# Attention output projection: quarter-unit scheduling, last-block ordering with kept weight tiles, and per-row-block final stores

A Trainium2 kernel in raw Bass for eight cores, reviewed for correctness before it was run.

## The reference

~~~python
import numpy as np
import jax
import jax.numpy as jnp
def _softmax(x, axis=-1):
    return jax.nn.softmax(x, axis=axis)
def _gelu(x):
    return jax.nn.gelu(x, approximate=True)
def _silu(x):
    return jax.nn.silu(x)
def _sigmoid(x):
    return jax.nn.sigmoid(x)
def _layernorm(x, axis=-1, eps=1e-5):
    m = jnp.mean(x, axis=axis, keepdims=True)
    v = jnp.var(x, axis=axis, keepdims=True)
    return (x - m) / jnp.sqrt(v + eps)
def _scatter_add(tgt, idx, src, axis=0):
    return tgt.at[idx].add(src)
def _segment_sum(src, seg, n):
    return jax.ops.segment_sum(src, seg, n)
kernel_name = 'mk_prb_d1_jaxref_2048_974eb0'
def setup_inputs(seed: int = 0):
    np.random.seed(seed)
    _w = jnp.asarray
    def _L0_attn_setup():
        import jax, jax.numpy as jnp
        import numpy as np
        NUM_HEADS = 16
        WINDOW = 128
        PERSIST = 16
        key = jax.random.key(seed)
        ks = jax.random.split(key, 6)
        B, S, D, L = (2, 2048, 2048, 512)
        sd = 1.0 / np.sqrt(D)
        sl = 1.0 / np.sqrt(L)
        return {'x': jax.random.normal(ks[0], (B, S, D), dtype=jnp.float32), 'Wq': jax.random.normal(ks[1], (D, D), dtype=jnp.float32) * sd, 'Wkv': jax.random.normal(ks[2], (D, L), dtype=jnp.float32) * sd, 'Wk': jax.random.normal(ks[3], (L, D), dtype=jnp.float32) * sl, 'Wv': jax.random.normal(ks[4], (L, D), dtype=jnp.float32) * sl, 'Wo': jax.random.normal(ks[5], (D, D), dtype=jnp.float32) * sd}
    _L0_attn_in = _L0_attn_setup()
    def _L0_ffn_setup():
        import jax, jax.numpy as jnp
        import numpy as np
        B, S, D, DFF = (4, 4096, 2048, 8192)
        CAPACITY_FACTOR = 0.5
        K = int(CAPACITY_FACTOR * S)
        key = jax.random.key(seed)
        ks = jax.random.split(key, 5)
        hidden_states = jax.random.normal(ks[0], (B, S, D), dtype=jnp.float32)
        router_weight = jax.random.normal(ks[1], (D,), dtype=jnp.float32) * 0.02
        router_bias = jnp.zeros((1,), dtype=jnp.float32)
        w1 = jax.random.normal(ks[2], (D, DFF), dtype=jnp.float32) * (1.0 / np.sqrt(D))
        b1 = jnp.zeros((DFF,), dtype=jnp.float32)
        w2 = jax.random.normal(ks[3], (DFF, D), dtype=jnp.float32) * (1.0 / np.sqrt(DFF))
        b2 = jnp.zeros((D,), dtype=jnp.float32)
        return {'hidden_states': hidden_states, 'router_weight': router_weight, 'router_bias': router_bias, 'w1': w1, 'b1': b1, 'w2': w2, 'b2': b2}
    _L0_ffn_in = _L0_ffn_setup()
    _d = {
        "L0_attn_x": _L0_attn_in["x"],
        "L0_attn_Wq": _L0_attn_in["Wq"],
        "L0_attn_Wkv": _L0_attn_in["Wkv"],
        "L0_attn_Wk": _L0_attn_in["Wk"],
        "L0_attn_Wv": _L0_attn_in["Wv"],
        "L0_attn_Wo": _L0_attn_in["Wo"],
        "L0_ffn_router_weight": _L0_ffn_in["router_weight"],
        "L0_ffn_router_bias": _L0_ffn_in["router_bias"],
        "L0_ffn_w1": _L0_ffn_in["w1"],
        "L0_ffn_b1": _L0_ffn_in["b1"],
        "L0_ffn_w2": _L0_ffn_in["w2"],
        "L0_ffn_b2": _L0_ffn_in["b2"],
    }
    _x0 = _d["L0_attn_x"]
    _d["L0_attn_x"] = jax.random.normal(jax.random.fold_in(jax.random.key(seed), 1), (16, 2048, 2048), dtype=_x0.dtype)
    del _x0
    return _d
def reference(L0_attn_x, L0_attn_Wq, L0_attn_Wkv, L0_attn_Wk, L0_attn_Wv, L0_attn_Wo, L0_ffn_router_weight, L0_ffn_router_bias, L0_ffn_w1, L0_ffn_b1, L0_ffn_w2, L0_ffn_b2):
    def _L0_attn_ref(x, Wq, Wkv, Wk, Wv, Wo):
        import jax, jax.numpy as jnp
        import numpy as np
        NUM_HEADS = 16
        WINDOW = 128
        PERSIST = 16
        B, S, D = x.shape
        H = NUM_HEADS
        hd = D // H
        scale = hd ** (-0.5)
        q = (x @ Wq).reshape(B, S, H, hd)
        kv_latent = x @ Wkv
        k = (kv_latent @ Wk).reshape(B, S, H, hd)
        v = (kv_latent @ Wv).reshape(B, S, H, hd)
        qi = jnp.arange(S)[:, None]
        ki = jnp.arange(S)[None, :]
        mask = (ki <= qi) & ((qi - ki < WINDOW) | (ki < PERSIST))
        scores = jnp.einsum('bqhd,bkhd->bhqk', q, k) * scale
        scores = jnp.where(mask[None, None], scores, jnp.finfo(scores.dtype).min)
        attn = jax.nn.softmax(scores, axis=-1)
        out = jnp.einsum('bhqk,bkhd->bqhd', attn, v).reshape(B, S, D)
        return out @ Wo
    def _L0_ffn_ref(hidden_states, router_weight, router_bias, w1, b1, w2, b2):
        import jax, jax.numpy as jnp
        import numpy as np
        B, S, D, DFF = (4, 4096, 2048, 8192)
        CAPACITY_FACTOR = 0.5
        K = int(CAPACITY_FACTOR * S)
        b, s, d = hidden_states.shape
        scores = jnp.einsum('bsd,d->bs', hidden_states, router_weight) + router_bias[0]
        top_scores, indices = jax.lax.top_k(scores, K)
        weights = jax.nn.sigmoid(top_scores)
        selected = jnp.take_along_axis(hidden_states, indices[:, :, None], axis=1)
        h = jax.nn.gelu(jnp.einsum('bkd,df->bkf', selected, w1) + b1)
        processed = jnp.einsum('bkf,fd->bkd', h, w2) + b2
        weighted = processed * weights[:, :, None]
        flat = hidden_states.reshape(b * s, d)
        flat_idx = (indices + jnp.arange(b)[:, None] * s).reshape(-1)
        out = flat.at[flat_idx].add(weighted.reshape(b * K, d))
        return out.reshape(b, s, d)
    x = L0_attn_x
    xn = _layernorm(x, axis=-1)
    x = x + _L0_attn_ref(xn, L0_attn_Wq, L0_attn_Wkv, L0_attn_Wk, L0_attn_Wv, L0_attn_Wo) + _L0_ffn_ref(xn, L0_ffn_router_weight, L0_ffn_router_bias, L0_ffn_w1, L0_ffn_b1, L0_ffn_w2, L0_ffn_b2)
    return x
~~~

## The kernel before

This version passed the check below.

Parts that the change does not touch are left out, as marked.

~~~python
import numpy as np
import ml_dtypes
import concourse.bass as bass
import concourse.mybir as mybir
from concourse.bass_utils import run_bass_kernel_spmd
F32 = mybir.dt.float32
BF16 = mybir.dt.bfloat16
AF = mybir.ActivationFunctionType
ALU = mybir.AluOpType
AX = mybir.AxisListType
BF = ml_dtypes.bfloat16
NCORES = 8
BPC = 2
S = 2048
Dm = 2048
DFF = 8192
L = 512
H = 16
HD = 128
PER = 16
BLK = 512
NB = BPC * S // BLK
BPB = S // BLK
NS = BLK // 128
NIT = NS * H
N_IT = NB * NIT
FB = 1024
NFB = BPC * S // FB
FS = FB // 128
SCALE = float(1.0 / np.sqrt(HD))
NEGBIG = -1.0e30
EPS = 1e-5
RT = 10
KS = 6
RB = 6
KC = 128 + PER
KW = KC + 128
GH = 4
T_WKV, T_WQ, T_WK, T_WV, T_WO, T_W1, T_W2 = 0, 4, 20, 24, 28, 44, 108
N_TILES = 172
N_FT = N_TILES - T_W1
def _build_masks():
    m = np.full((3, 128, KW), NEGBIG, dtype=np.float32)
    r = np.arange(128)[:, None]
    j = np.arange(128)[None, :]
    m[:, :, KC:][:, j <= r] = 0.0
    m[1, :, :128][(j < PER) | (j > r)] = 0.0
    m[2, :, :128][j > r] = 0.0
    m[2, :, 128:KC] = 0.0
    return m.astype(BF)
class Plan:
    def __init__(self):
        self.units = []
        self.index = {}
        self.ring = []
        self.ring_end = []
        self.first_tile = {}
        self.parts = {}
        self.nslots = {}
        self.evac = []
        self.n_evac = {"V": 0, "A": 0}
        for key in [("rw",), ("b1",), ("rb",)] + [("b2", j) for j in range(4)]:
            self.unit(key, "A")
        for u in range(4):
            self.transposes(0, u)
        for fb in range(NFB):
            self.ffn(fb)
        self.ffn_units = len(self.units)
        for p in range(-1, NB + 1):
            self.period(p)
        self.slots = [(p, l) for p in range(-1, NB + 1) for l in range(self.nslots[p])]
        self.base = [(m, sl, pr) for m in range(NB - 1) for sl in range(4) for pr in range(2)]
        self.base += [(NB - 1, sl, pr) for pr in range(2) for sl in range(4)]
    def tiles(self, ids):
        n = len(self.ring)
        self.ring += ids
        self.ring_end += [None] * len(ids)
        return n
    def unit(self, key, engine, n=None):
        g = len(self.units)
        self.units.append(key)
        self.index[key] = g
        self.first_tile[g] = n
        self.n_evac[engine] += 1
        self.evac.append((engine, self.n_evac[engine]))
        return g
    def transposes(self, fb, u):
        self.unit(("tr", fb, u, 0), "V")
        self.unit(("tr", fb, u, 1), "A" if fb == 0 else "V")
    def ffn(self, fb):
        for q in range(4):
            for g in range(4):
                n = self.tiles([T_W1 + (q * 4 + g) * 4 + r for r in range(4)])
                first = q == 0 and g == 0
                order = [(jj, half) for jj in range(4) for half in range(2)]
                if first:
                    order = [(jj, half) for half in range(2) for jj in range(4)]
                for jj, half in order:
                    if fb == 0 and first and (jj, half) == (0, 1):
                        for u in range(4, FS):
                            self.transposes(0, u)
                    self.unit(("f1", fb, q, g * 4 + jj, half), "A", n)
                self.ring_end[n:n + 4] = [len(self.units)] * 4
                if q == 0 and g == 1:
                    self.unit(("gate", fb, 0), "A")
                    self.unit(("gate", fb, 1), "A")
            for sl in range(4):
                n = self.tiles([T_W2 + (q * 4 + sl) * 4 + r for r in range(4)])
                for s in range(FS):
                    self.unit(("f2", fb, q, sl, s), "V", n)
                    i = sl * FS + s
                    if q == 3 and fb + 1 < NFB and i % 3 == 2 and i // 3 < FS:
                        self.transposes(fb + 1, i // 3)
                self.ring_end[n:n + 4] = [len(self.units)] * 4
    def period(self, p):
        todo = []
        def whole(key, engine, n):
            todo.append((self.unit(key, engine, n), 0, 1))
        def halves(key, engine, n):
            g = self.unit(key, engine, n)
            todo.append((g, 0, 2))
            todo.append((g, 1, 2))
        def out(m, subs):
            for sl in range(4):
                n = self.tiles([T_WO + sl * 4 + r for r in range(4)])
                for s in subs:
                    halves(("wo", m, sl, s), "V", n)
                self.ring_end[n:n + 4] = [len(self.units)] * 4
        if 1 <= p < NB:
            out(p - 1, range(NS))
        if p + 1 < NB:
            n = self.tiles([T_WKV + r for r in range(4)])
            for j in range(4):
                halves(("kvl", p + 1, j), "A", n)
            self.ring_end[n:n + 4] = [len(self.units)] * 4
            for g in range(4):
                n = self.tiles([T_WQ + g * 4 + r for r in range(4)])
                for j in range(4):
                    halves(("q", p + 1, g * 4 + j), "V", n)
                self.ring_end[n:n + 4] = [len(self.units)] * 4
            for t in range(4):
                n = self.tiles([T_WK + t])
                for j in range(4):
                    whole(("k", p + 1, t * 4 + j), "A", n)
                self.ring_end[n] = len(self.units)
            for t in range(4):
                n = self.tiles([T_WV + t])
                for s in range(NS):
                    whole(("v", p + 1, t, s), "V", n)
                self.ring_end[n] = len(self.units)
        if p == NB - 1:
            out(p, (0, 1))
        if p == NB:
            out(p - 1, (2, 3))
        cost = {"wo": 8, "kvl": 8, "q": 8, "k": 4, "v": 4}
        if 0 <= p < NB:
            total = sum(cost[self.units[g][0]] for g, _, _ in todo)
            self.nslots[p] = NIT
            done = 0
            for part in todo:
                key = self.units[part[0]]
                c = cost[key[0]]
                first = 2 * H + 5 if key[:2] == ("wo", p) else 0
                l = max(first, min(NIT - 1, int((done + c / 2) * NIT / total)))
                self.parts.setdefault((p, l), []).append(part)
                done += c
        else:
            first = 0 if p < 0 else 4
            l = first - 1
            for part in todo:
                if part[1] == 0:
                    l += 1
                self.parts.setdefault((p, l), []).append(part)
            self.nslots[p] = l + 2
    def finished(self, slot):
        return [g for g, part, of in self.parts.get(slot, []) if part == of - 1]
    def evacuated(self, key):
        return self.evac[self.index[key]]
def build():
    nc = bass.Bass("TRN2", target_bir_lowering=False)
    P = Plan()
    U = P.index
    x_d = nc.dram_tensor("x", [BPC, S, Dm], F32, kind="ExternalInput").ap()
    wq_d = nc.dram_tensor("wq", [Dm, Dm], F32, kind="ExternalInput").ap()
    wkv_d = nc.dram_tensor("wkv", [Dm, L], F32, kind="ExternalInput").ap()
    wk_d = nc.dram_tensor("wk", [L, Dm], F32, kind="ExternalInput").ap()
    wv_d = nc.dram_tensor("wv", [L, Dm], F32, kind="ExternalInput").ap()
    wo_d = nc.dram_tensor("wo", [Dm, Dm], F32, kind="ExternalInput").ap()
    rw_d = nc.dram_tensor("rw", [Dm], F32, kind="ExternalInput").ap()
    rb_d = nc.dram_tensor("rb", [1], F32, kind="ExternalInput").ap()
    w1_d = nc.dram_tensor("w1", [Dm, DFF], F32, kind="ExternalInput").ap()
    b1_d = nc.dram_tensor("b1", [DFF], F32, kind="ExternalInput").ap()
    w2_d = nc.dram_tensor("w2", [DFF, Dm], F32, kind="ExternalInput").ap()
    b2_d = nc.dram_tensor("b2", [Dm], F32, kind="ExternalInput").ap()
    y_d = nc.dram_tensor("y", [BPC, S, Dm], F32, kind="ExternalOutput").ap()
    wt_d = nc.dram_tensor("wt", [N_TILES, 128, 4, 512], BF16).ap()
    xnT_d = nc.dram_tensor("xnT_d", [NB, 128, 16, BLK], BF16).ap()
    acc_d = nc.dram_tensor("acc_d", [NFB, 4, 128, FS, 512], F32).ap()
# ... lines 199 to 201 left out
    def tile_source(t):
# ... lines 203 to 206 left out
        elif t < T_WV:
            w, r, c = wk_d, 0, t - T_WK
        elif t < T_WO:
            w, r, c = wv_d, 0, t - T_WV
        elif t < T_W1:
            w, r, c = wo_d, (t - T_WO) % 4, (t - T_WO) // 4
        elif t < T_W2:
            w, r, c = w1_d, (t - T_W1) % 4, (t - T_W1) // 4
        else:
            q, rest = (t - T_W2) // 16, (t - T_W2) % 16
            w, r, c = w2_d, q * 4 + rest % 4, rest // 4
        return w[r * 512:(r + 1) * 512,
                 c * 512:(c + 1) * 512].rearrange("(c p) n -> p c n", p=128)
    _BASE = 16512
# ... lines 221 to 232 left out
    b2bc = A("b2bc", [128, 4, 512], BF16, o + 3072)
    s0c = A("s0c", [128, NB * NS], F32, o + 7168)
    s1c = A("s1c", [128, NB * NS], F32, o + 7296)
    rstd = A("rstd", [128, NB * NS], F32, o + 7424)
    vareps = A("vareps", [128, NB * NS], F32, o + 7552)
    mhalf = A("mhalf", [128, 1], F32, o + 7680)
    tgate = A("tgate", [128, NB * NS], F32, o + 7712)
    gcol = A("gcol", [128, NB * NS], F32, o + 7840)
    bnst = [A("bnst%d" % j, [128, 24], F32, o + 7968 + 96 * j) for j in range(2)]
    mvar = [A("mvar%d" % j, [128, 2], F32, o + 8160 + 32 * j) for j in range(2)]
# ... lines 243 to 253 left out
    hT = A("hT", [128, 16, FB], BF16, o_hT)
    xnT2 = A("xnT2", [128, 2, 16, BLK], BF16, o_xnT)
    xln = [A("xln%d" % j, [128, Dm], F32, o_ln + 8192 * j) for j in range(2)]
    xn = [A("xn%d" % j, [128, 16, 128], BF16, o_ln + 16384 + 4096 * j) for j in range(2)]
    xn0 = [A("xn0_%d" % j, [128, 16, 128], BF16, o_ln + 4096 * j) for j in range(6)]
    b2stage = A("b2stage", [1, Dm], BF16, o_hT + 28672)
    qT = [A("qT0", [128, H, BLK], BF16, o_ln), A("qT1", [128, H, BLK], BF16, o_acc)]
    vper = [A("vper%d" % j, [128, Dm], BF16, o_ln + 16384 + 4096 * j) for j in range(2)]
    vbuf = A("vbuf", [128, KS, Dm], BF16, o_acc + 16384)
    base = [A("base%d" % j, [128, 2, 512], F32, o_acc + 40960 + 4096 * j)
            for j in range(RB)]
    kbuf = A("kbuf", [128, H, KS, KC], BF16, o_hT)
    kvlatT = A("kvlatT", [128, 4, BLK], BF16, o_hT + 27648)
    kper = [A("kper%d" % j, [128, H, PER], BF16, o_hT + 31744 + 512 * j) for j in range(2)]
    xnT = [A("xnT%d" % j, [128, 16, BLK], BF16, o_xnT + 16384 * j) for j in range(2)]
    ps_f = [nc.alloc_psum_tensor("ps%d" % j, [128, 512], F32) for j in range(8)]
    ps_d, ps_s, ps_p, ps_o = ps_f[0:4], ps_f[4:6], ps_f[6], ps_f[7]
# ... lines 271 to 276 left out
    def sem(name):
        return nc.alloc_semaphore(name)
# ... lines 279 to 291 left out
    v_gate, v_ini, v_b2 = sem("v_gate"), sem("v_ini"), sem("v_b2")
    l_base = [sem("l_base%d" % j) for j in range(RB)]
    st_y = [sem("st_y%d" % j) for j in range(RB)]
    l_xnT = [sem("l_xnT%d" % j) for j in range(2)]
    g_k, v_per = sem("g_k"), sem("v_per")
# ... lines 297 to 301 left out
    def wait_evicted(e, key):
        engine, n = P.evacuated(key)
        e.wait_ge(evac_sem[engine], n)
    def wait_ffn_evicted(e, j):
        g = max(g for g in range(P.ffn_units - 8, P.ffn_units) if g % 8 == j)
        engine, n = P.evac[g]
        e.wait_ge(evac_sem[engine], n)
    def wait_tile(e, n):
        j = n % RT
        if n < N_FT:
            e.wait_ge(lc_ring[j], 16 * (n // RT + 1))
        else:
            e.wait_ge(l_ring[j], 16 * (n // RT + 1 - len(range(j, N_FT, RT))))
    def wait_stored(e, n):
        e.wait_ge(st_ring[n % RT], 16 * (n // RT + 1))
    def wait_x0(e, u):
        e.wait_ge(l_x0[u], 32 if u < 4 else 16)
    def x_rows(fb, u):
        row = fb * FB + u * 128
        return x_d[row // S, row % S:row % S + 128, :]
    def var_unit(fb, u):
        if u < 2:
# ... lines 324 to 326 left out
    def base_n(m, sl, s):
        return P.base.index((m, sl, s // 2))
    def slot_k(n):
        return n % KS
    def window(it):
        t = it // NIT % BPB * NS + it % NIT // H
        return t >= 1, t >= 2
    def columns(it):
        back, first = window(it)
        return slice(0 if back else KC, KW)
    def spread(m):
        return NS * (m + 1) + m // BPB + 1
    def firsts(it):
        return len([i for i in range(GH - 1, it + 1, GH) if window(i)[1]])
    def tensor_program(e):
        def chunk(n, c):
            return ring[(n + c // 4) % RT], c % 4
        def bank_free(g):
            if g >= P.ffn_units + 4:
                engine, n = P.evac[g - 4]
                e.wait_ge(evac_sem[engine], n)
            elif g >= P.ffn_units:
                wait_ffn_evicted(e, g - P.ffn_units)
            elif g >= 8:
                engine, n = P.evac[g - 8]
                e.wait_ge(evac_sem[engine], n)
        def setup():
            e.wait_ge(d_id, 32)
# ... lines 355 to 367 left out
        def transposes(g):
            fb, u, hf = P.units[g][1:]
            bank_free(g)
            if fb == 0:
                e.wait_ge(a_xn, u + 1)
                src = xn0[u % 6]
            else:
                e.wait_ge(v_xn, (fb - 1) * FS + u + 1)
                src = xn[u % 2]
# ... lines 377 to 380 left out
        def gate(g):
            hf = P.units[g][2]
            bank_free(g)
            if g == U["gate", 0, 0]:
# ... lines 385 to 391 left out
        def ffn1(g):
            fb, q, j, half = P.units[g][1:]
            n = P.first_tile[g]
            bank_free(g)
# ... lines 396 to 406 left out
        def ffn2(g):
            fb, q, sl, s = P.units[g][1:]
            n = P.first_tile[g]
            bank_free(g)
# ... lines 411 to 419 left out
        def dense(g, part, parts):
            key = P.units[g]
            kind, m = key[0], key[1]
            ps, n = bank(g), P.first_tile[g]
            if part == 0:
                bank_free(g)
            nk = 4 if kind in ("k", "v") else 16
            c0, c1 = part * nk // parts, (part + 1) * nk // parts
            if kind in ("kvl", "q"):
                if kind == "kvl" and key[2] == 0 and part == 0:
                    e.wait_ge(l_xnT[m % 2], 16 * (m // 2 + 1))
                j = key[2] % 4
                for c in range(c0, c1):
                    if j == 0 and c % 4 == 0:
                        wait_tile(e, n + c // 4)
                    w, cc = chunk(n, c)
                    i = e.matmul(ps[:], w[:, cc, j * 128:(j + 1) * 128],
                                 xnT[m % 2][:, c, :], start=(c == 0), stop=(c == 15))
            elif kind == "k":
                j = key[2] % 4
                if j == 0:
                    wait_tile(e, n)
                    wait_evicted(e, ("kvl", m, 3))
                for c in range(4):
                    i = e.matmul(ps[:], ring[n % RT][:, c, j * 128:(j + 1) * 128],
                                 kvlatT[:, c, :], start=(c == 0), stop=(c == 3))
            elif kind == "v":
                s = key[3]
                if s == 0:
                    wait_tile(e, n)
                for c in range(4):
                    i = e.matmul(ps[:], kvlatT[:, c, s * 128:(s + 1) * 128],
                                 ring[n % RT][:, c, :], start=(c == 0), stop=(c == 3))
            elif kind == "wo":
                sl, s = key[2], key[3]
                if sl == 0 and part == 0:
                    e.wait_ge(a_av, (m * NIT + (s + 1) * H) // GH)
                for c in range(c0, c1):
                    if s % 2 == 0 and c % 4 == 0:
                        wait_tile(e, n + c // 4)
                    w, cc = chunk(n, c)
                    i = e.matmul(ps[:], qT[m % 2][:, c, s * 128:(s + 1) * 128],
                                 w[:, cc, :], start=(c == 0), stop=(c == 15))
            if part == parts - 1:
                i.then_inc(t_d, 1)
        def scores(it):
            m, s, h = it // NIT, it % NIT // H, it % H
            b2 = it % 2
            if it % NIT == 0:
                wait_evicted(e, ("q", m, 15))
                wait_evicted(e, ("k", m, 15))
            if it % NIT == 0:
                e.wait_ge(g_k, spread(m))
            if it >= 2:
                e.wait_ge(a_exp, it - 1)
            else:
                wait_ffn_evicted(e, 4 + b2)
            back, first = window(it)
            q = qT[m % 2][:, h, s * 128:(s + 1) * 128]
            a, b = slot_k(m * NS + s + KS - 1), slot_k(m * NS + s)
            ps = ps_s[b2]
            keys = kbuf[:, h, :, :].rearrange("p s n -> p (s n)")
            if back and a < b:
                i = e.matmul(ps[:, 0:KW], q, keys[:, a * KC:a * KC + KW],
                             start=True, stop=True)
            else:
                if back:
                    e.matmul(ps[:, 0:KC], q, keys[:, a * KC:(a + 1) * KC],
# ... lines 488 to 491 left out
        def transpose_p(it):
            p, j = p_sb[it // GH % 2], it % GH
            e.wait_ge(v_p, it + 1)
            if it >= 1:
                e.wait_ge(a_pT, it)
            else:
                wait_ffn_evicted(e, 6)
            back, first = window(it)
            pT = as_bf(ps_p)
            if back:
                e.transpose(pT[:, 0:128], p[:, j, 0:128], id_bf[:])
            i = e.transpose(pT[:, 128:256], p[:, j, KC:KW], id_bf[:])
            if first and j == GH - 1:
                e.wait_ge(v_fst, firsts(it))
                i = e.transpose(pT[:, 256:384],
                                p_fst[it // GH % 2][:].rearrange("p j n -> p (j n)"), id_bf[:])
            i.then_inc(t_pT, 1)
        def attend(it):
            m, s, h = it // NIT, it % NIT // H, it % H
            if it % NIT == 0:
                wait_evicted(e, ("v", m, 3, NS - 1))
            if it % (NIT * BPB) == 0:
                e.wait_ge(v_per, GH * (m // BPB + 1))
            e.wait_ge(a_pT, it + 1)
            j = it % GH
            if j == 0:
                if it >= GH:
                    e.wait_ge(a_av, it // GH)
                else:
                    wait_ffn_evicted(e, 7)
            back, first = window(it)
            p = pT_sb[it % 2]
            hs = slice(h * 128, (h + 1) * 128)
# ... lines 525 to 528 left out
            i = e.matmul(out, vbuf[:, slot_k(m * NS + s), hs], p[:, 128:256],
                         start=(j == 0 and not back), stop=(j == GH - 1 and not first))
            if first and j == GH - 1:
                for k in range(GH):
                    hs = slice((h - j + k) * 128, (h - j + k + 1) * 128)
# ... lines 534 to 567 left out
        for g in range(U["f1", 0, 0, 3, 1] + 1, P.ffn_units):
            kind = P.units[g][0]
            if kind == "tr":
                transposes(g)
            elif kind == "gate":
                gate(g)
            elif kind == "f1":
                ffn1(g)
            else:
                ffn2(g)
        for p, l in P.slots:
            it = p * NIT + l
            if 0 <= it < N_IT and p >= 0:
                scores(it)
# ... lines 582 to 587 left out
    def vector_program(e):
# ... lines 589 to 593 left out
        def norm_stats(fb, u, ks=range(4)):
            nonlocal n_bn
            if fb == 0:
                wait_x0(e, u)
            else:
                e.wait_ge(l_x[u % 2], 16 * ((fb - 1) * 4 + u // 2 + 1))
            for k in ks:
                src = acc[:, k, u, :] if fb == 0 else xln[u % 2][:, k * 512:(k + 1) * 512]
                e.bn_stats(bnst[u % 2][:, k * 6:(k + 1) * 6], src).then_inc(v_bn, 1)
                n_bn += 1
# ... lines 604 to 617 left out
        def norm_apply(fb, u):
# ... lines 619 to 622 left out
            elif fb > 1:
                e.wait_ge(t_d, U["tr", fb - 1, u + 6, 1] + 1)
            else:
                e.wait_ge(t_d, U["tr", 0, 7, 1] + 1)
            e.tensor_scalar(xn[u % 2][:], xln[u % 2][:].rearrange("p (c n) -> p c n", n=128),
# ... lines 628 to 661 left out
        def add_ffn2(fb, q, sl, s):
            g = U["f2", fb, q, sl, s]
            r = fb * FS + s
            if q == 0:
                e.wait_ge(v_b2, (fb * 4 + sl) * FS + s + 1)
            else:
                wait_evicted(e, ("f2", fb, q - 1, sl, s))
            e.wait_ge(t_d, g + 1)
# ... lines 670 to 686 left out
        for fb in range(NFB):
            for q in range(4):
                after = q == 3 and fb + 1 < NFB
                for u in range(2 if after else 0):
                    norm_stats(fb + 1, u)
                    norm_var(fb + 1, u)
# ... lines 693 to 711 left out
        def evict(g):
            key = P.units[g]
            kind, m = key[0], key[1]
            ps = bank(g)
# ... lines 716 to 718 left out
            elif kind == "v":
# ... lines 720 to 723 left out
                if m > 0 and s == 0:
                    e.wait_ge(t_av, (m - 1) * NIT + 2 * H + 4 * t + 4)
                i = e.tensor_copy(vbuf[:, slot_k(m * NS + s), t * 512:(t + 1) * 512], ps[:])
            elif kind == "wo":
                sl, s = key[2], key[3]
                n = base_n(m, sl, s)
                e.wait_ge(l_base[n % RB], 16 * (n // RB + 1))
                i = e.tensor_tensor(base[n % RB][:, s % 2, :], ps[:],
                                    base[n % RB][:, s % 2, :], ALU.add)
            i.then_inc(v_d, 1)
        def persist(b):
# ... lines 735 to 742 left out
        def mask(it):
            m, s = it // NIT, it % NIT // H
            t = (m % BPB) * NS + s
            cols = columns(it)
            ps = ps_s[it % 2]
            e.wait_ge(t_sc, it + 1)
            e.tensor_tensor(ps[:, cols], ps[:, cols], masks_sb[:, min(t, 2), cols],
                            ALU.add).then_inc(v_msk, 1)
        def row_max(it):
# ... lines 752 to 771 left out
        for p, l in P.slots:
            it = p * NIT + l
            for g in before:
                if P.evac[g][0] == "V":
                    evict(g)
            before = P.finished((p, l))
            if p >= 0 and 0 <= it - 1 < N_IT:
                invert(it - 1)
            if p >= 0 and l == 0 and p % BPB == 0 and p < NB:
                persist(p // BPB)
            if p >= 0 and 0 <= it < N_IT:
# ... lines 783 to 789 left out
    def scalar_program(e):
# ... lines 791 to 794 left out
        def setup():
            for key in [("rw",), ("b1",), ("rb",)] + [("b2", j) for j in range(4)]:
# ... lines 797 to 802 left out
                elif key[0] == "rb":
                    i = e.activation(out=rbh[:], in_=ps[:, 0:1], func=AF.Copy, scale=0.5)
                else:
                    i = e.copy(b2bc[:, key[1], :], ps[:])
                i.then_inc(a_d, 1)
# ... lines 808 to 835 left out
        def load_x(fb, u):
            if u >= 2:
                e.wait_ge(v_xn, (fb - 1) * FS + u - 1)
            elif fb > 1:
                e.wait_ge(v_xn, (fb - 2) * FS + u + 7)
            else:
                e.wait_ge(t_d, U["tr", 0, 7, 1] + 1)
            e.dma_start(out=xln[u % 2][:], in_=x_rows(fb, u)).then_inc(l_x[u % 2], 16)
# ... lines 844 to 889 left out
        def evict(g):
            key = P.units[g]
            kind, m = key[0], key[1]
            ps = bank(g)
            e.wait_ge(t_d, g + 1)
            if kind == "kvl":
                i = e.copy(kvlatT[:, key[2], :], ps[:])
            elif kind == "k":
                j = key[2]
                if m > 0:
                    e.wait_ge(t_sc, (m - 1) * NIT + 2 * H + j + 1)
                sk = slot_k(m * NS)
                src = ps[:].rearrange("p (s n) -> p s n", n=128)
                if sk + NS <= KS:
                    i = e.copy(kbuf[:, j, sk:sk + NS, 0:128], src)
                else:
                    e.copy(kbuf[:, j, sk:KS, 0:128], src[:, 0:KS - sk, :])
                    i = e.copy(kbuf[:, j, 0:sk + NS - KS, 0:128], src[:, KS - sk:NS, :])
# ... lines 908 to 917 left out
        def copy_pT(it):
            e.wait_ge(t_pT, it + 1)
            if it >= 2:
                e.wait_ge(t_av, it - 1)
            back, first = window(it)
            cols = slice(0 if back else 128, 384 if first and it % GH == GH - 1 else 256)
            e.copy(pT_sb[it % 2][:, cols], as_bf(ps_p)[:, cols]).then_inc(a_pT, 1)
        def copy_out(it):
            m, s, h = it // NIT, it % NIT // H, it % H
            e.wait_ge(t_av, it + 1)
            e.copy(qT[m % 2][:, h - GH + 1:h + 1, s * 128:(s + 1) * 128],
                   ps_o[:].rearrange("p (j n) -> p j n", n=128)).then_inc(a_av, 1)
        before = []
        for p, l in P.slots:
            it = p * NIT + l
            if p >= 0 and 0 <= it - 2 < N_IT:
                copy_pT(it - 2)
# ... lines 935 to 942 left out
    def sync_program(e):
# ... lines 944 to 956 left out
        for i in range(3):
            e.dma_start(out=masks_sb[:, i, :], in_=masks_d[i]).then_inc(d_mask, 16)
        wait_tile(e, 7)
        for n in range(N_FT):
            wait_tile(e, n)
            e.dma_start(out=wt_d[P.ring[n]], in_=ring[n % RT][:]).then_inc(st_ring[n % RT], 16)
        n_kvl = 0
        for n in range(N_FT, len(P.ring)):
            t = P.ring[n]
            if n - RT < N_FT:
                wait_stored(e, n - RT)
            e.wait_ge(t_d, P.ring_end[n - RT])
            if n < 2 * N_FT:
                wait_stored(e, n - N_FT)
            if n == NFB * N_FT:
                e.wait_ge(c_att, 16 * T_W1)
                e.wait_ge(st_xnT, 16 * NB)
                e.wait_ge(t_d, U["f1", NFB - 1, 3, 15, 1] + 1)
            if t == T_WKV:
                for m in range(NB):
                    if m == 0 and n_kvl == 0 or m == n_kvl + 1:
                        if m >= 2:
                            e.wait_ge(t_d, U["q", m - 2, 15] + 1)
                        e.dma_start(out=xnT[m % 2][:],
                                    in_=xnT_d[m]).then_inc(l_xnT[m % 2], 16)
                n_kvl += 1
            e.dma_start(out=ring[n % RT][:], in_=wt_d[t]).then_inc(l_ring[n % RT], 16)
        for j in range(RB):
            e.wait_ge(st_y[j], 16 * len(range(j, len(P.base), RB)))
    def gpsimd_program(e):
        e.dma_start(out=stg_bf[:], in_=rw_d.rearrange("(p c) -> p c", c=128)
                    ).then_inc(d_small, 16)
        e.dma_start(out=rb_sb[:], in_=rb_d[None, :]).then_inc(d_small, 16)
        e.dma_start(out=b2stage[:], in_=b2_d[None, :]).then_inc(d_small, 16)
        def load_cast(n):
            if n >= RT:
                e.wait_ge(t_d, P.ring_end[n - RT])
                wait_stored(e, n - RT)
            e.dma_start(out=ring[n % RT][:],
                        in_=tile_source(P.ring[n])).then_inc(lc_ring[n % RT], 16)
        def inverse_std(fb, u):
            i = fb * FS + u
            e.wait_ge(v_var, i + 1)
            e.tensor_tensor(rstd[:, i:i + 1], vareps[:, i:i + 1], mhalf[:],
                            ALU.pow).then_inc(g_rstd, 1)
        def store_acc(fb, sl):
            wait_evicted(e, ("f2", fb, 3, sl, FS - 1))
            e.dma_start(out=acc_d[fb, sl], in_=acc[:, sl, :, :]).then_inc(st_acc[sl], 16)
        def load_acc(fb, sl):
            row = fb * FB
            e.wait_ge(st_acc[sl], 16 * fb)
            e.dma_start(out=acc[:, sl, :, :],
                        in_=x_d[row // S, row % S:row % S + FB, sl * 512:(sl + 1) * 512]
                        .rearrange("(s p) n -> p s n", p=128)).then_inc(l_acc[sl], 16)
        e.wait_ge(v_set, 2)
        inverse_std(0, 0)
# ... lines 1013 to 1032 left out
        for fb in range(NFB):
            last = fb + 1 == NFB
            n = RT
            for q in range(3):
                for i in range(8):
                    if fb == 0:
                        while n < min((q * 8 + i + 1) * 4 + RT, 12 * 8 + RT + 4):
                            load_cast(n)
                            n += 1
                    elif fb < 3 and (q, i) < (2, 6):
                        e.wait_ge(t_d, U["f1", fb, q, i * 4, 0] + 1 if i < 4
                                  else U["f2", fb, q, i - 4, 0] + 1)
                        t = next(casts)
                        e.dma_start(out=wt_d[t], in_=tile_source(t)).then_inc(c_att, 16)
# ... lines 1047 to 1051 left out
            casts_of(110)
            if not last:
                inverse_std(fb + 1, 0)
                inverse_std(fb + 1, 1)
            casts_of(122)
            if not last:
                inverse_std(fb + 1, 2)
                inverse_std(fb + 1, 3)
            store_acc(fb, 0)
            casts_of(126)
            if not last:
                inverse_std(fb + 1, 4)
                inverse_std(fb + 1, 5)
            store_acc(fb, 1)
            casts_of(N_FT)
            if not last:
                inverse_std(fb + 1, 6)
                inverse_std(fb + 1, 7)
                load_acc(fb + 1, 0)
            store_acc(fb, 2)
            if not last:
                load_acc(fb + 1, 1)
            store_acc(fb, 3)
            if not last:
                load_acc(fb + 1, 2)
                load_acc(fb + 1, 3)
        for b in range(BPC):
            e.memset(vper[b][:], 0.0).then_inc(g_zero, 1)
        for sl in range(4):
            e.wait_ge(st_acc[sl], 16 * NFB)
        def load_base(n):
            m, sl, pr = P.base[n]
            s = m % 2 * NS + pr * 2
            if n >= RB:
                e.wait_ge(st_y[n % RB], 16 * (n // RB))
            e.dma_start(out=base[n % RB][:],
                        in_=acc_d[m // 2, sl][:, s:s + 2, :]).then_inc(l_base[n % RB], 16)
        def store_y(n):
            m, sl, pr = P.base[n]
            row = m * BLK + pr * 256
            wait_evicted(e, ("wo", m, sl, pr * 2 + 1))
            e.dma_start(out=y_d[row // S, row % S:row % S + 256, sl * 512:(sl + 1) * 512]
                        .rearrange("(s p) n -> p s n", p=128),
                        in_=base[n % RB][:]).then_inc(st_y[n % RB], 16)
        def first_keys(m):
            b = m // BPB
            wait_evicted(e, ("k", m, 15))
            if m % BPB == 0:
                e.tensor_copy(kper[b][:], kbuf[:, :, slot_k(m * NS), 0:PER]).then_inc(g_k, 1)
                e.wait_ge(g_k, spread(m) - NS)
            for s in range(NS):
                e.tensor_copy(kbuf[:, :, slot_k(m * NS + s), 128:KC],
                              kper[b][:]).then_inc(g_k, 1)
        for n in range(RB):
            load_base(n)
        first_keys(0)
        first_keys(1)
        for n in range(len(P.base)):
            store_y(n)
            if n >= 1 and n + RB - 1 < len(P.base):
                load_base(n + RB - 1)
            m = P.base[n][0]
            if m + 2 < NB and P.base[n + 1][0] > m:
                first_keys(m + 2)
    with nc.Block() as block:
        @block.tensor
        def _(e):
            tensor_program(e)
        @block.vector
        def _(e):
            vector_program(e)
        @block.scalar
        def _(e):
            scalar_program(e)
        @block.sync
        def _(e):
            sync_program(e)
        @block.gpsimd
        def _(e):
            gpsimd_program(e)
    return nc
_NC_CACHE = {}
def kernel(L0_attn_x, L0_attn_Wq, L0_attn_Wkv, L0_attn_Wk, L0_attn_Wv, L0_attn_Wo,
           L0_ffn_router_weight, L0_ffn_router_bias, L0_ffn_w1, L0_ffn_b1,
           L0_ffn_w2, L0_ffn_b2):
    x = np.ascontiguousarray(np.asarray(L0_attn_x, dtype=np.float32))
    weights = {
        "wq": np.ascontiguousarray(np.asarray(L0_attn_Wq, dtype=np.float32)),
        "wkv": np.ascontiguousarray(np.asarray(L0_attn_Wkv, dtype=np.float32)),
        "wk": np.ascontiguousarray(np.asarray(L0_attn_Wk, dtype=np.float32)),
        "wv": np.ascontiguousarray(np.asarray(L0_attn_Wv, dtype=np.float32)),
        "wo": np.ascontiguousarray(np.asarray(L0_attn_Wo, dtype=np.float32)),
        "rw": np.ascontiguousarray(np.asarray(L0_ffn_router_weight, dtype=np.float32)),
        "rb": np.ascontiguousarray(np.asarray(L0_ffn_router_bias, dtype=np.float32)),
# ... lines 1146 to 1154 left out
    for c in range(NCORES):
        d = {"x": x[c * BPC:(c + 1) * BPC]}
        d.update(weights)
        in_maps.append(d)
    res = run_bass_kernel_spmd(nc, in_maps, core_ids=list(range(NCORES)))
    return np.concatenate([r["y"] for r in res.results], axis=0)
# ... lines 1161 to 1179 left out
~~~

## The change

The change spreads the dense projection work more evenly between attention steps by cutting each 16-matmul unit into four parts instead of two. For the last block it projects row block 2 inside the last attention period, so that only row block 3 is left for the tail. The tail visits the slices in the order 3, 2, 0, 1, reusing the Wo tiles of slices 3 and 2 that are still in the ring and reloading only slices 0 and 1. The last outputs are stored per 128-row block, so that the final DMAs are smaller and start sooner.

~~~diff
--- before.py
+++ after.py
@@ -58,8 +58,9 @@
         self.parts = {}
         self.nslots = {}
         self.evac = []
         self.n_evac = {"V": 0, "A": 0}
+        self.last_out = {}
         for key in [("rw",), ("b1",), ("rb",)] + [("b2", j) for j in range(4)]:
             self.unit(key, "A")
         for u in range(4):
             self.transposes(0, u)
@@ -69,9 +70,10 @@
         for p in range(-1, NB + 1):
             self.period(p)
         self.slots = [(p, l) for p in range(-1, NB + 1) for l in range(self.nslots[p])]
         self.base = [(m, sl, pr) for m in range(NB - 1) for sl in range(4) for pr in range(2)]
-        self.base += [(NB - 1, sl, pr) for pr in range(2) for sl in range(4)]
+        self.base += [(NB - 1, sl, 0) for sl in range(4)]
+        self.base += [(NB - 1, sl, 1) for sl in (3, 2, 0, 1)]
     def tiles(self, ids):
         n = len(self.ring)
         self.ring += ids
         self.ring_end += [None] * len(ids)
@@ -115,29 +117,30 @@
     def period(self, p):
         todo = []
         def whole(key, engine, n):
             todo.append((self.unit(key, engine, n), 0, 1))
-        def halves(key, engine, n):
+        def quarters(key, engine, n):
             g = self.unit(key, engine, n)
-            todo.append((g, 0, 2))
-            todo.append((g, 1, 2))
-        def out(m, subs):
-            for sl in range(4):
-                n = self.tiles([T_WO + sl * 4 + r for r in range(4)])
+            for i in range(4):
+                todo.append((g, i, 4))
+        def out(m, subs, slices=range(4), kept={}):
+            for sl in slices:
+                n = kept[sl] if sl in kept else self.tiles([T_WO + sl * 4 + r for r in range(4)])
                 for s in subs:
-                    halves(("wo", m, sl, s), "V", n)
+                    quarters(("wo", m, sl, s), "V", n)
                 self.ring_end[n:n + 4] = [len(self.units)] * 4
+                self.last_out[sl] = n
         if 1 <= p < NB:
             out(p - 1, range(NS))
         if p + 1 < NB:
             n = self.tiles([T_WKV + r for r in range(4)])
             for j in range(4):
-                halves(("kvl", p + 1, j), "A", n)
+                quarters(("kvl", p + 1, j), "A", n)
             self.ring_end[n:n + 4] = [len(self.units)] * 4
             for g in range(4):
                 n = self.tiles([T_WQ + g * 4 + r for r in range(4)])
                 for j in range(4):
-                    halves(("q", p + 1, g * 4 + j), "V", n)
+                    quarters(("q", p + 1, g * 4 + j), "V", n)
                 self.ring_end[n:n + 4] = [len(self.units)] * 4
             for t in range(4):
                 n = self.tiles([T_WK + t])
                 for j in range(4):
@@ -149,22 +152,21 @@
                     whole(("v", p + 1, t, s), "V", n)
                 self.ring_end[n] = len(self.units)
         if p == NB - 1:
             out(p, (0, 1))
+            out(p, (2,))
         if p == NB:
-            out(p - 1, (2, 3))
-        cost = {"wo": 8, "kvl": 8, "q": 8, "k": 4, "v": 4}
+            out(p - 1, (3,), (3, 2, 0, 1), {sl: self.last_out[sl] for sl in (2, 3)})
         if 0 <= p < NB:
-            total = sum(cost[self.units[g][0]] for g, _, _ in todo)
+            total = 4 * len(todo)
             self.nslots[p] = NIT
             done = 0
             for part in todo:
                 key = self.units[part[0]]
-                c = cost[key[0]]
-                first = 2 * H + 5 if key[:2] == ("wo", p) else 0
-                l = max(first, min(NIT - 1, int((done + c / 2) * NIT / total)))
+                first = (2 if key[3] < 2 else 3) * H + 5 if key[:2] == ("wo", p) else 0
+                l = max(first, min(NIT - 1, int((done + 2) * NIT / total)))
                 self.parts.setdefault((p, l), []).append(part)
-                done += c
+                done += 4
         else:
             first = 0 if p < 0 else 4
             l = first - 1
             for part in todo:
@@ -454,9 +456,9 @@
                 sl, s = key[2], key[3]
                 if sl == 0 and part == 0:
                     e.wait_ge(a_av, (m * NIT + (s + 1) * H) // GH)
                 for c in range(c0, c1):
-                    if s % 2 == 0 and c % 4 == 0:
+                    if (s % 2 == 0 or m == NB - 1) and c % 4 == 0:
                         wait_tile(e, n + c // 4)
                     w, cc = chunk(n, c)
                     i = e.matmul(ps[:], qT[m % 2][:, c, s * 128:(s + 1) * 128],
                                  w[:, cc, :], start=(c == 0), stop=(c == 15))
@@ -980,10 +982,11 @@
                         e.dma_start(out=xnT[m % 2][:],
                                     in_=xnT_d[m]).then_inc(l_xnT[m % 2], 16)
                 n_kvl += 1
             e.dma_start(out=ring[n % RT][:], in_=wt_d[t]).then_inc(l_ring[n % RT], 16)
+        last = [n % RB for n in range(len(P.base) - 4, len(P.base))]
         for j in range(RB):
-            e.wait_ge(st_y[j], 16 * len(range(j, len(P.base), RB)))
+            e.wait_ge(st_y[j], 16 * (len(range(j, len(P.base), RB)) + last.count(j)))
     def gpsimd_program(e):
         e.dma_start(out=stg_bf[:], in_=rw_d.rearrange("(p c) -> p c", c=128)
                     ).then_inc(d_small, 16)
         e.dma_start(out=rb_sb[:], in_=rb_d[None, :]).then_inc(d_small, 16)
@@ -1085,8 +1088,14 @@
             if n >= RB:
                 e.wait_ge(st_y[n % RB], 16 * (n // RB))
             e.dma_start(out=base[n % RB][:],
                         in_=acc_d[m // 2, sl][:, s:s + 2, :]).then_inc(l_base[n % RB], 16)
+        def store_last(n, s):
+            m, sl, pr = P.base[n]
+            row = m * BLK + s * 128
+            wait_evicted(e, ("wo", m, sl, s))
+            e.dma_start(out=y_d[row // S, row % S:row % S + 128, sl * 512:(sl + 1) * 512],
+                        in_=base[n % RB][:, s % 2, :]).then_inc(st_y[n % RB], 16)
         def store_y(n):
             m, sl, pr = P.base[n]
             row = m * BLK + pr * 256
             wait_evicted(e, ("wo", m, sl, pr * 2 + 1))
@@ -1105,15 +1114,20 @@
         for n in range(RB):
             load_base(n)
         first_keys(0)
         first_keys(1)
-        for n in range(len(P.base)):
+        n_last = len(P.base) - 4
+        for n in range(n_last):
             store_y(n)
             if n >= 1 and n + RB - 1 < len(P.base):
                 load_base(n + RB - 1)
             m = P.base[n][0]
             if m + 2 < NB and P.base[n + 1][0] > m:
                 first_keys(m + 2)
+        for sl in range(4):
+            store_last(P.base.index((NB - 1, sl, 1)), 2)
+        for n in range(n_last, len(P.base)):
+            store_last(n, 3)
     with nc.Block() as block:
         @block.tensor
         def _(e):
             tensor_program(e)
~~~

## The check

The check is the build for the chip, then a run in the instruction-level simulator with its race detector on. The run must end, and the outputs must be finite and agree with the reference within bounds. The ways it can end:

A. it passes
B. a data race: two accesses to the same memory (SBUF, PSUM or DRAM) that nothing orders, a PSUM bank conflict among them
C. a semaphore race: a wait that different increments can meet, or an increment or clear that is not ordered with a wait and can change what the wait sees
D. deadlock or hang: instructions wait on each other for ever, whether the build finds the cycle, the simulator stops, or the run times out
E. NaN or inf turns up in an output or on the way
F. wrong values: finite, but they differ from the reference by more than the check allows
G. a read of memory that was never written or still holds another tile's data, or an access out of bounds
H. the build refuses the kernel: no space, an operand or instruction that the hardware rules do not allow, or a check of the builder such as low-precision accumulation
I. the chip stops the program with an error

## The review, before the run

Constants: NB=8, NIT=64, H=16, GH=4, RT=10, RB=6. `P.base` has 64 entries and `n_last` is 60.

**Weight ring, kept tiles.** Call the tiles of `out(p, (2,))` N0..N0+15, so slices 2 and 3 are N0+8..N0+15. The tail adds N0+16..N0+23.
- N0+16 and N0+17 overwrite N0+6 and N0+7, which are finished after (wo,7,1,2).
- N0+18..N0+21 overwrite slice 2. `ring_end` for slice 2 is rewritten after (wo,7,2,3), and sync waits `t_d` for it.
- N0+22 and N0+23 overwrite slice 3, which is released earlier.
- The tail consumes 3, 2, 0, 1, so no load waits for a unit that needs that load. Safe.
- `wait_tile` now runs for every m=7 unit and its counts match. The default `kept={}` is never mutated.

**Schedule.** Parts stay in unit order, because `done` grows and `first` goes 0, 37, 53. In period 7 there are 112 parts: wo(6) takes slots 0–36, rows 0 and 1 of block 7 start at 37, and row 2 starts at 55. The k and v positions in other periods hardly move, so their `t_sc` and `t_av` waits still lie in the past. No cycle found.

**PSUM.** One dense unit is open at a time. `bank_free` runs at part 0 and `t_d` rises at the last part. Safe.

**base buffers.** Row 2 of block 7 uses n=62, 63, 61, 60. `load_base(62)` follows `store_y(57)` and `load_base(63)` follows `store_y(58)`. Both depend only on rows 0 and 1, so there is no deadlock. `store_last(n, 2)` reads half 0 while Vector writes half 1, so they are disjoint.

**st_y counts.** `load_base(60)` waits for 160, and exactly ten stores precede it. At the end slots 0–3 have 10+2=12 stores against a wait of 16·(11+1), and slots 4 and 5 have 10 against 10. Safe.

**qT, attention result into the projection.** ScalarE writes it in `copy_out` and raises `a_av`. TensorE reads it in `dense`. The only direct guard is:

`if sl == 0 and part == 0: e.wait_ge(a_av, (m * NIT + (s + 1) * H) // GH)`

It assumes that slice 0 is the first slice of each row block. That holds for `out(p, (0, 1))` and `out(p, (2,))`. It does not hold for the tail, `out(p - 1, (3,), (3, 2, 0, 1), ...)`. There (wo,7,3,3) and (wo,7,2,3) run first, and the wait for `a_av >= 128` comes only with the third unit.

Looking for another edge:
- `attend(508)` waits `a_av >= 127`, so copy_out(507) and heads 0–11 are ordered.
- `copy_out(511)` writes `qT[1][:, 12:16, 384:512]`. The last quarter of (wo,7,3,3) reads c=12..15 at columns 384:512, which are the same bytes.
- `bank_free` for that unit waits for Vector's eviction of (wo,7,0,2), which is issued in period 7.
- `wait_tile` waits for ring loads issued earlier by sync.
- Tensor program order places the unit at slot (8,4), after attend(511), but that orders nothing on ScalarE.

The Trainium skill's architecture overview says that engines run in parallel and only semaphores order them. No chain of semaphores leads from copy_out(511) to these two units. The old tail started with slice 0, so it had the wait.

Timing probably hides the fault in the values. Twelve 512-column matmuls precede the first conflicting read, while the copy covers 512 elements per partition. The expected symptom is therefore a race report, with numerics a lesser risk.

**Numerics and shapes.** The contraction order is unchanged. `store_last` moves [128,512] to matching rows and columns.

The least trusted place is the `sl == 0` guard against the (3, 2, 0, 1) order.

A 6%, B 87%, C 1%, D 2%, E 0.5%, F 2%, G 1%, H 0.4%, I 0.1%

Forecast: B

## The result

The version failed with a data race.

~~~text
RaceCondition: Single-core race (core 0)
READ(qT1_108) without proper synchronization with prior op WRITE(qT1_108) which is Activation instruction #1939, but this READ is only synchronized with Activation instructions through #1938.
Prior Instruction I-44991 : ACT TensorCopy out=[dt.bfloat16@qT1_108_set+6528:[[8192, 128], [512, 4], [1, 128]]] in=[dt.float32@ps7_set:[[512, 128], [1, 512]]]  update:S[a_av]++1
Current Instruction I-32040 :  PE Matmult out=[dt.float32@ps0_set:[[512, 128], [1, 512]]] in=[dt.bfloat16@ring9_52_set:[[2048, 128], [1, 512]], dt.bfloat16@qT1_108_set+6528:[[8192, 128], [1, 128]]] start_tensor_calc=False stop_tensor_calc=False tile_size=(128, 128) tile_position=(0, 0) 
~~~

## The repair

A later version passed the same check. Against the failing version:

~~~diff
--- before.py
+++ after.py
@@ -448,19 +448,19 @@
             elif kind == "v":
                 s = key[3]
                 if s == 0:
                     wait_tile(e, n)
                 for c in range(4):
                     i = e.matmul(ps[:], kvlatT[:, c, s * 128:(s + 1) * 128],
                                  ring[n % RT][:, c, :], start=(c == 0), stop=(c == 3))
             elif kind == "wo":
                 sl, s = key[2], key[3]
-                if sl == 0 and part == 0:
+                if (sl == 0 or m == NB - 1) and part == 0:
                     e.wait_ge(a_av, (m * NIT + (s + 1) * H) // GH)
                 for c in range(c0, c1):
                     if (s % 2 == 0 or m == NB - 1) and c % 4 == 0:
                         wait_tile(e, n + c // 4)
                     w, cc = chunk(n, c)
                     i = e.matmul(ps[:], qT[m % 2][:, c, s * 128:(s + 1) * 128],
                                  w[:, cc, :], start=(c == 0), stop=(c == 15))
             if part == parts - 1:
                 i.then_inc(t_d, 1)
~~~

## Why

The conflict is over `qT[1]`, the buffer whose query columns ScalarE overwrites with attention output in `copy_out` and TensorE then reads in `dense` for the output projection. The direct guard between the two is

`if sl == 0 and part == 0: e.wait_ge(a_av, (m * NIT + (s + 1) * H) // GH)`

It protects a whole row block only if slice 0 is projected first. The other slices carry no `a_av` wait and rely on TensorE having passed this one.

The change breaks that for the tail: `out(p - 1, (3,), (3, 2, 0, 1), ...)`. For block 7, row block 3, the units run in the order (wo,7,3,3), (wo,7,2,3), (wo,7,0,3), (wo,7,1,3). The wait for `a_av >= (7*64 + 64)//4 = 128` comes with the third unit. The version before used slices 0 to 3 in order, so the wait came first.

The message can be decoded from the printed code.

- **The write.** It goes from `ps7`, which is `ps_o`, to `qT1` at offset 6528 = 12·512 + 384, four heads of 128 columns. That is heads 12 to 15 of row block 3, and the copy raises `a_av`.
- **The read.** It starts at the same offset with 128 columns, so it is contraction step c=12, with neither start nor stop set. It is the first step of the unit that touches those bytes.
- **The unit.** The read uses ring slot 9. The FFN uses 4·128 = 512 ring tiles. Periods −1 and 0 use 28 each, and periods 1 to 6 use 44 each, so period 7 starts at tile 832. Row block 2 of block 7 starts at 864, its slice 3 at 876, and c=12 uses tile 879, which is slot 9. The tail keeps that tile for (wo,7,3,3). Slice 2 would use tile 875, slot 5.

So the reader is the first tail unit and the writer is `copy_out(511)`, the 128th and last increment of `a_av`.

The message says that the read is ordered with ScalarE through #1938, one instruction short of #1939. That fits `attend(511)`, whose `e.wait_ge(a_pT, it + 1)` orders TensorE behind `copy_pT(511)`. `copy_out(511)` itself waits for `t_av >= 512`, so it comes after that attend. The other waits before the read do not reach it: `bank_free` points at the eviction of (wo,7,0,2), and `wait_tile` at a ring load. The listing does not print which call #1938 is.

The repair is one line: `if (sl == 0 or m == NB - 1) and part == 0:`. Every unit of block 7 now waits at its first part. For (wo,7,3,3) that means `a_av >= 128`, which only completion of `copy_out(511)` supplies. This cures the fault: the read cannot start before the write has finished. The wait has no cycle, because the wait in `copy_out(511)` itself, on `t_av`, is for matmuls that the in-order TensorE program issues earlier, and the repaired version passed.

Of the added waits, only the one on (wo,7,3,3) was needed. The ones on (wo,7,2,3) and (wo,7,1,3) follow it on the same engine, and the extra waits for rows 0, 1 and 2 of block 7 repeat a condition already met by slice 0. The kept tiles, the quarter units, the new base order and `store_last` were left as they were and passed with the repair, so none of them had to change.

The evidence does not settle what the failing version would have computed: the run stopped at the race, and no value comparison is shown.

## On a chip

It could do harm, though the timing probably hides it: the skill's architecture overview says engines run in parallel and are ordered only by semaphores, so nothing on a chip would make the read wait for that write. By the skill's rates twelve warm 512-column matmuls take about 2.6 µs before c=12, while a 512-element ScalarE copy takes about 0.6 µs, so the copy should normally win. If ScalarE were late, the projection would read query values in place of attention output and give finite wrong results in the last 128 rows; this is not run.

## The review in hindsight

The review was right in letter, place and mechanism. The step that decided it was reading the guard as an assumption about order: "It assumes that slice 0 is the first slice of each row block." It then tested that assumption against the `out` calls for the last block and found the tail order (3, 2, 0, 1) to be the exception. It also gave the exact overlap, heads 12 to 15 at columns 384:512, which is the offset the tool printed, and named (wo,7,3,3) as the unit.

There is one small gap in its search for another edge. The one order with ScalarE that it listed was `attend(508)` with `a_av >= 127`, and it said that coming after `attend(511)` orders nothing on ScalarE. The nearer one is `e.wait_ge(a_pT, it + 1)` in `attend(511)`, which reaches `copy_pT(511)`. That edge still stops before `copy_out(511)`, because `copy_out` waits for `t_av`, so the conclusion holds. Working it out would have predicted that the read falls just short of the write, as the message reports.

## What to carry to other kernels

When a change reorders a loop, look for waits placed under "first trip" conditions such as `sl == 0` and ask whether that trip still comes first in every caller. A guard that later trips inherit by program order protects nothing that is moved in front of it. Then walk the remaining waits before the moved read and check how far along the producer engine each one reaches; stopping one instruction short of the write is enough for a race.
